# A change to a kernel

A Trainium2 kernel in raw Bass. Each change is traced through the code before it is run; then its result is given, and at the end why.

## The inputs

From the reference program:

~~~python
kernel_name = 'mk_prb_d1_jaxref_r4_4902b3'
_drawn_inputs = setup_inputs
def setup_inputs(seed: int=0):
    np.random.seed(seed)
    _w = jnp.asarray
    def _L0_attn_setup():
        import jax, jax.numpy as jnp
        import numpy as np
        DIM = 256
        H = 16
        HD = DIM // H // 2
        LAMBDA_INIT = 0.8 - 0.6 * float(np.exp(-0.3 * 0))
        EPS = 1e-05
        def _rms_norm(x, w, eps):
            return x * jax.lax.rsqrt(jnp.mean(jnp.square(x), axis=-1, keepdims=True) + eps) * w
        key = jax.random.key(seed)
        ks = jax.random.split(key, 9)
        B, N = (4, 1024)
        return {'x': jax.random.normal(ks[0], (B, N, DIM), jnp.float32), 'w_qkv': jax.random.normal(ks[1], (3 * DIM, DIM), jnp.float32) * 0.02, 'w_proj': jax.random.normal(ks[2], (DIM, DIM), jnp.float32) * 0.02, 'b_proj': jnp.zeros((DIM,), jnp.float32), 'lambda_q1': jax.random.normal(ks[3], (HD,), jnp.float32) * 0.1, 'lambda_k1': jax.random.normal(ks[4], (HD,), jnp.float32) * 0.1, 'lambda_q2': jax.random.normal(ks[5], (HD,), jnp.float32) * 0.1, 'lambda_k2': jax.random.normal(ks[6], (HD,), jnp.float32) * 0.1, 'sub_norm_w': jnp.ones((2 * HD,), jnp.float32)}
    _L0_attn_in = _L0_attn_setup()
    def _L0_ffn_setup():
        import jax, jax.numpy as jnp
        import numpy as np
        B, S, D, E, F = (4, 512, 256, 8, 1024)
        key = jax.random.key(seed)
        k0, k1, k2, k3 = jax.random.split(key, 4)
        x = jax.random.normal(k0, (B, S, D), dtype=jnp.float32)
        wg = jax.random.normal(k1, (D, E), dtype=jnp.float32) * 0.02
        w_gate = jax.random.normal(k2, (E, D, F), dtype=jnp.float32) * 0.02
        w_down = jax.random.normal(k3, (E, F, D), dtype=jnp.float32) * 0.02
        return {'x': x, 'wg': wg, 'w_gate': w_gate, 'w_down': w_down}
    _L0_ffn_in = _L0_ffn_setup()
    _d = {'L0_attn_x': _L0_attn_in['x'], 'L0_attn_w_qkv': _L0_attn_in['w_qkv'], 'L0_attn_w_proj': _L0_attn_in['w_proj'], 'L0_attn_b_proj': _L0_attn_in['b_proj'], 'L0_attn_lambda_q1': _L0_attn_in['lambda_q1'], 'L0_attn_lambda_k1': _L0_attn_in['lambda_k1'], 'L0_attn_lambda_q2': _L0_attn_in['lambda_q2'], 'L0_attn_lambda_k2': _L0_attn_in['lambda_k2'], 'L0_attn_sub_norm_w': _L0_attn_in['sub_norm_w'], 'L0_ffn_wg': _L0_ffn_in['wg'], 'L0_ffn_w_gate': _L0_ffn_in['w_gate'], 'L0_ffn_w_down': _L0_ffn_in['w_down']}
    _x0 = _d['L0_attn_x']
    _d['L0_attn_x'] = jax.random.normal(jax.random.fold_in(jax.random.key(seed), 1), (4, 1024, 256), dtype=_x0.dtype)
    del _x0
    return _d
def setup_inputs(seed=0):
    import zlib
    import numpy as np
    out = dict(_drawn_inputs(seed))
    spreads = {'L0_attn_b_proj': (0.0, 0.1), 'L0_attn_sub_norm_w': (1.0, 0.2)}
    factors = {'L0_attn_lambda_q1': 64.0,
     'L0_attn_lambda_k1': 64.0,
     'L0_attn_lambda_q2': 8.0,
     'L0_attn_lambda_k2': 8.0}
    for name, (base, spread) in spreads.items():
        noise = np.random.default_rng([zlib.crc32(name.encode()), seed]).standard_normal(out[name].shape)
        drawn = base * np.exp(spread * noise) if base else spread * noise
        out[name] = jnp.asarray(drawn.astype(out[name].dtype))
    for name, factor in factors.items():
        out[name] = (out[name] * factor).astype(out[name].dtype)
    return out
~~~

## The kernel

This version passes the check below. Parts that the changes do not touch are left out, as marked.

~~~python
from contextlib import ExitStack
import numpy as np
import concourse.bass as bass
from concourse import mybir
P = 128
F32 = mybir.dt.float32
F32R = mybir.dt.float32r
BF16 = mybir.dt.bfloat16
I32 = mybir.dt.int32
ALU = mybir.AluOpType
ACT = mybir.ActivationFunctionType
AX = mybir.AxisListType
B, N, D = 4, 1024, 256
H, HD = 16, 8
VW = 2 * HD
T = B * N
NT = T // P
TB = N // P
KC = D // P
E, F = 8, 1024
C = 2 * T // E
FC = F // P
G = B * H
NTERM = 6
STACK = NTERM * HD
NEG = 2
# ... lines 27 to 36 left out
KEYS = 64
# ... lines 38 to 42 left out
QUAD = 32
LAMBDA_INIT = 0.8 - 0.6 * float(np.exp(-0.3 * 0))
EPS = 1e-5
SCALE = float(HD) ** -0.5
ROOT_BITS = float(0x5F3759DF)
F32_MAX = float(np.finfo(np.float32).max)
# ... lines 49 to 51 left out
CH = 512
# ... lines 53 to 57 left out
TILES = E * C // P
GROUP = 8
BETWEEN = 18
# ... lines 61 to 66 left out
FIRST_CODE = 134 * 2 ** 7
# ... lines 68 to 70 left out
HALF = 64
SROWS = STACK + NEG
FULL = HALF + SROWS
PIECES = ((0, 25), (25, SROWS), (HALF, HALF + 25), (HALF + 25, FULL))
X_PIECES = 16
def build_program(nc, x, w_qkv_t, w_proj_t, b_proj, lambdas, norm_w, wg, w_gate, w_down, out):
    ctx = ExitStack()
    with ctx:
        def sb(name, shape, dt):
            return ctx.enter_context(nc.sbuf_tensor(name, shape, dt))
        def sem(name):
            return ctx.enter_context(nc.semaphore(name))
        q_stack = nc.dram_tensor("q_stack", (NPART, G, 2, HD, N), BF16, kind="Internal").ap()
        k_stack = nc.dram_tensor("k_stack", (NPART, G, 2, HD, N), BF16, kind="Internal").ap()
# ... lines 85 to 91 stand in the diff
        def at(name, columns, first):
            return nc.alloc_sbuf_tensor_at(name, [P, columns], F32, offset=slab_at + 4 * first)
        def rounded_at(name, columns, first):
            return nc.alloc_sbuf_tensor_at(name, [P, columns], F32R, offset=slab_at + 4 * first)
# ... lines 96 to 111 left out
        v_stage = [slab[:, first:first + V_STAGE].rearrange("p (h t w) -> p h t w", h=H, t=TB)
                   for slab, first in ((arena_v, 2 * W_PART), (arena_v, 2 * W_PART + V_STAGE), (arena_r, 4 * CH))]
        w_ring = [arena[:, 0:4 * W_PART].rearrange("p (w i n) -> p w i n", w=2, i=2) for arena in (arena_v, arena_x)]
        w_parts = [rounded_at(f"w_parts{s}", 4 * W_PART, first)[:, :].rearrange("p (w i n) -> p w i n", w=2, i=2)
                   for s, first in ((0, SLAB_X + SLAB_T), (1, 0))]
# ... lines 117 to 122 left out
        w_qk = sb("w_qk", [P, KC, 2 * D], F32)
        max_qk = [qk_ring[:, k] for k in range(MAX_SLOTS)]
        score_qk = [later_slots[:, k] for k in range(SCORE_SLOTS)]
        w_v_router = sb("w_v_router", [P, KC, D + E], F32)
        w_proj = sb("w_proj", [P, KC, D], F32)
        b_sb = sb("b_sb", [P, D], F32)
# ... lines 129 to 134 left out
        half_factor = sb("half_factor", [P, 2], F32)
        ident = sb("ident", [P, P], F32)
        ident_bf = sb("ident_bf", [P, P], BF16)
# ... lines 138 to 143 stand in the diff
        rstd = sb("rstd", [P, NT], F32)
        logits = sb("logits", [P, NT, E], F32)
        lg_work = sb("lg_work", [P, NT, E], F32)
        lg_rest = sb("lg_rest", [P, NT, E], F32)
        expert_m8 = sb("expert_m8", [P, E], F32)
        token_code = sb("token_code", [P, 2, NT], BF16)
        top = sb("top", [P, 2, NT], F32)
        choice_m8 = sb("choice_m8", [P, 2, NT], F32)
        mask = sb("mask", [P, 2, NT, E], F32)
        mask_bf = sb("mask_bf", [P, 2, NT, E], BF16)
        earlier = sb("earlier", [P, 2, NT + 1, E], BF16)
# ... lines 155 to 158 left out
        loc = sb("loc", [P, 2, NT], F32)
        keep = sb("keep", [P, 2, NT], F32)
        slot = sb("slot", [P, 2, NT], F32)
# ... lines 162 to 168 stand in the diff
        numbers = arena_x[:, 0:2 * W_PART].bitcast(BF16).rearrange("p (n k) -> p n k", n=P)
        low_side = arena_x[:, 2 * W_PART:4 * W_PART].bitcast(BF16).rearrange("p (n k) -> p n k", n=P)
        tile_side = arena_r[:, 4 * CH:8 * CH].bitcast(BF16).rearrange("p (n k) -> p n k", n=TILES)
# ... lines 172 to 174 left out
        rows_out = slabs_r[:, 2, :].rearrange("p (s t d) -> p s t d", s=2, t=4)
# ... lines 176 to 185 left out
        gathered = sb("gathered", [P, 2, 2, D], F32)
# ... lines 187 to 194 left out
        proj_parts = rounded_at("proj_parts", 2 * KC * D, SLAB_X + SLAB_T + SLAB_V + 8 * CH)[:, :].rearrange(
            "p (i k n) -> p i k n", i=2, k=KC)
        banks = ctx.enter_context(nc.psum_tensor("banks", [P, 8, CH], F32))
# ... lines 198 to 200 left out
        OT_BANK = 5
        FIRST_ROWS_BANK, ROWS_BANK = 6, 2
        DOWN_BANK = 6
# ... lines 204 to 209 stand in the diff
        small_in = sem("small_in")
        consts = sem("consts")
        w_proj_ready = sem("w_proj_ready")
# ... lines 213 to 224 left out
        xn_out = sem("xn_out")
        code_step = sem("code_step")
        numbers_ready = sem("numbers_ready")
# ... lines 228 to 233 stand in the diff
        middle_ready = sem("middle_ready")
        parts_ready = sem("parts_ready")
        parts_out = [sem(f"parts_out{i}") for i in range(PARTS)]
# ... lines 237 to 253 left out
        down_psum = sem("down_psum")
        down_copied = sem("down_copied")
        rows_stored = [sem(f"rows_stored{i}") for i in range(2)]
# ... lines 257 to 280 left out
        x_again = [sem(f"x_again{i}") for i in range(B)]
        gather_in = [sem(f"gather_in{i}") for i in range(2)]
        acc_ready = sem("acc_ready")
# ... lines 284 to 298 left out
        ROOT_HEADS = ((0, H), (H, 2 * H), (2 * H, 3 * H), (3 * H, G - 4), (G - 4, G))
# ... lines 300 to 359 left out
        def _(sp):
            w_columns = w_qkv_t.rearrange("(k p) n -> p k n", p=P)
            sp.dma_start(w_v_router[:, :, D:D + E], wg.rearrange("(k p) e -> p k e", p=P)).then_inc(w_v_in, 16)
            for i in range(NT // LN_CHUNK):
# ... lines 364 to 367 left out
                if i == 0:
                    sp.dma_start(w_v_router[:, :, 0:D], w_columns[:, :, 2 * D:3 * D]).then_inc(w_v_in, 16)
            sp.dma_start(w_qk[:], w_columns[:, :, 0:2 * D]).then_inc(w_qk_in, 16)
# ... lines 371 to 374 left out
            def load_gate(e, s):
                sp.dma_start(w_ring[s][:, 0, LO].rearrange("p (k f) -> p k f", k=KC), w_gate[bass.ds(e, 1)].rearrange("e (k p) f -> p (e k) f", p=P)).then_inc(gate_in[s], 16)
# ... lines 377 to 384 left out
            for b in range(B - 1):
                store_rows(b)
            store_v(0)
            store_rows(B - 1)
            load_gate(0, 0)
            for b in range(1, B):
                store_v(b)
            def load_run(g, s, plane, run):
# ... lines 393 to 395 left out
                if plane == 0:
                    rows = q_stack[part:part + 1, g, s].broadcast_to([terms, HD, N])
                else:
                    rows = k_stack[0:terms, g, s]
                sp.dma_start(to, rows).then_inc(max_in[g % MAX_SLOTS], 16)
# ... lines 401 to 413 left out
            def load_score_piece(g, piece):
                k = g % SCORE_SLOTS
                first, last = PIECES[piece]
# ... lines 417 to 420 left out
                sp.dma_start(score_qk[k][first:last], full_stack[g, first:last]).then_inc(score_in[k], 16)
# ... lines 422 to 424 left out
            def neg_rows_in(g):
                k = g % MAX_SLOTS
                sp.wait_ge(neg_turned, g + 1)
                if g < EARLY_HEADS:
                    for s in range(2):
                        rows = max_qk[k][HALF * s + STACK:HALF * s + SROWS, 0, :].rearrange("r (t b i) -> r t b i", b=P // QUAD, i=QUAD)
                        for b in range(P // QUAD):
                            first = QUAD * b + NEG * TB * s
                            sp.dma_start(rows[:, :, b, :], neg_blocks[first:first + NEG * TB, g % 2, :]).then_inc(neg_in[k], 16)
                else:
                    for b in range(P // QUAD):
                        first = HALF * (1 - b // 2) + STACK
                        rows = max_qk[k][first:first + NEG, 0, :].rearrange("r (u b i) -> r u b i", b=2, i=QUAD)
                        sp.dma_start(rows[:, :, b % 2, :], neg_blocks[QUAD * b:QUAD * (b + 1), g % 2, :]).then_inc(neg_in[k], 16)
            def store_piece(g, piece):
                k = g % MAX_SLOTS
                first, last = PIECES[piece]
                if piece == 0:
                    sp.wait_ge(neg_in[k], neg_landed(g))
                sp.dma_start(full_stack[g, first:last], max_qk[k][first:last]).then_inc(full_out[k], 16)
            def load_down(e, s):
                sp.dma_start(w_ring[s][:, 1, LO].rearrange("p (f d) -> p f d", f=FC), w_down[bass.ds(e, 1)].rearrange("e (k p) d -> p (e k) d", p=P)).then_inc(down_in[s], 16)
            def chunk(rows, n):
                return rows[bass.ds(n * CH, CH), :].rearrange("(t p) d -> p t d", p=P)
            for b in range(B):
                for m in range(4):
# ... lines 451 to 454 left out
                    sp.dma_start(stack[:, g0:g0 + H // 2].rearrange("j g s d n -> (g s d) j n"), parts[:, n % PARTS]).then_inc(parts_out[n % PARTS], 16)
                    if n == 2:
                        sp.wait_ge(v_out[0], 32)
# ... lines 458 to 463 stand in the diff
                            sp.wait_ge(parts_out[s], stored_by(s, s))
                    if HEAD_AT <= n < HEAD_AT + 4:
                        load_plane(0, (n - HEAD_AT) // 2, (n - HEAD_AT) % 2)
            for s in range(PARTS):
                sp.wait_ge(parts_out[s], stored_by(4 * B - 1, s))
# ... lines 469 to 471 left out
            def expert_step(n):
# ... lines 473 to 482 left out
                if n < SLOTS:
                    for half in range(2):
                        load_v_half(n, half)
# ... lines 486 to 493 stand in the diff
                    load_down(e + 2, e % 2)
                for h in range(late_heads.start):
                    if join_chunk(h) == n:
                        for piece in range(len(PIECES)):
                            store_piece(h, piece)
            for n in range(2 * E):
                expert_step(n)
            X_TILES = NT // X_PIECES
            def load_x(j):
                tiles = slice(X_TILES * j, X_TILES * (j + 1))
                sp.dma_start(acc[:, tiles, :], x_tiles[:, tiles, :]).then_inc(x_again[j * B // X_PIECES], 16)
            def max_runs(g, h, phase, phases):
                runs = [(s, plane, run) for s in range(2) for plane in range(2) for run in range(len(RUNS))]
                share = len(runs) // len(phases)
                at = phases.index(phase)
                if at == 0:
# ... lines 510 to 515 stand in the diff
                    if neg_turn_step(h) // STEPS + 1 == g and phase == 0:
                        neg_rows_in(h)
                    if store_step(h) == g:
                        if h < G - 4 and 1 <= phase <= 4:
                            store_piece(h, phase - 1)
                        if h >= G - 4 and phase == 1:
                            for piece in range(len(PIECES)):
                                store_piece(h, piece)
                for h in range(SCORE_SLOTS, G):
                    if score_load_step(h) == g:
                        if h < G - 4 and phase >= 4:
                            load_score_piece(h, phase - 4)
                        if h >= G - 4 and phase in (4, 5):
                            for piece in range(2 * (phase - 4), 2 * (phase - 3)):
                                load_score_piece(h, piece)
                if 1 <= g <= G - SLOTS:
                    if phase == 2:
                        sp.wait_ge(pv_done, KG * g)
                        load_v_half(g - 1 + SLOTS, 0)
                    if phase == 3:
                        load_v_half(g - 1 + SLOTS, 1)
                for h in range(late_heads.start):
                    if g == 0 and join_chunk(h) + 1 >= 2 * E and phase < 4:
                        max_runs(g, h + MAX_SLOTS, phase, (0, 1, 2, 3))
# ... lines 540 to 545 stand in the diff
            def attention_step(g):
                for phase in range(PHASES):
                    attention_phase(g, phase)
# ... lines 549 to 551 left out
                sp.wait_ge(y_ready, t + OUT_TILES)
                sp.dma_start(out_tiles[:, t:t + OUT_TILES, :], acc[:, t:t + OUT_TILES, :]).then_inc(stored, 16)
            sp.wait_ge(stored, 16 * NT // OUT_TILES)
# ... lines 555 to 560 stand in the diff
                                    base=0, pattern=[[-1, P]], channel_multiplier=1).then_inc(consts, 1)
            nc.gpsimd.affine_select(out=ident_bf[:], in_=zeros, compare_op=ALU.not_equal, fill=1.0,
                                    base=0, pattern=[[-1, P]], channel_multiplier=1).then_inc(consts, 1)
            nc.gpsimd.affine_select(out=before[:], in_=zeros, compare_op=ALU.is_ge, fill=1.0,
                                    base=0, pattern=[[-1, P]], channel_multiplier=1).then_inc(consts, 1)
            nc.gpsimd.iota(expert_m8[:], pattern=[[1, E]], base=-E, channel_multiplier=0,
                           allow_small_or_imprecise_dtypes=True).then_inc(consts, 1)
# ... lines 568 to 570 left out
            nc.gpsimd.iota(token_code[:, :, 0:1], pattern=[[0, 2], [0, 1]], base=P, channel_multiplier=1,
                           allow_small_or_imprecise_dtypes=True).then_inc(code_step, 1)
            for k in range(5):
# ... lines 574 to 579 stand in the diff
                s = n % 2
                if n >= 2:
                    pool.wait_ge(rows_t_psum, n - 1)
                for t in range(4):
                    nc.gpsimd.indirect_dma_start(
                        out=rows_in[:, s, t, :], out_offset=None, in_=token_rows,
                        in_offset=bass.IndirectOffsetOnAxis(ap=token_i[:, 4 * n + t:4 * n + t + 1], axis=0)).then_inc(rows_in_s[s], 16)
            pool.wait_ge(xn_out, 16 * B)
            pool.wait_ge(xt_psum, KC * NT // 4)
            for i in range(4):
                nc.gpsimd.iota(numbers[:, i * P // 4:(i + 1) * P // 4, :], pattern=[[1, P // 4], [0, 2 * NT]], base=i * P // 4,
                               channel_multiplier=0, allow_small_or_imprecise_dtypes=True).then_inc(numbers_ready, 1)
            pool.wait_ge(map_ready, 1)
            for n in range(2):
                find_rows(n)
            for s in range(PARTS):
                pool.wait_ge(parts_out[s], stored_by(4 * B - 1, s))
            pool.wait_ge(qk_psum, 4 * B)
            def scale_heads(g):
                pool.wait_ge(inv_ready, g + 1)
                nc.gpsimd.tensor_tensor(inv_sum[:], inv_sum[:], half_factor[:].unsqueeze(2).broadcast_to([P, 2, TB]),
                                        ALU.mult).then_inc(lam_applied, 1)
                pool.wait_ge(lam_applied, g + 1)
                nc.gpsimd.tensor_tensor(o_scaled[:], o_turned_sb[:, :, :, 0:VW],
                                        inv_sum[:].unsqueeze(3).broadcast_to([P, 2, TB, VW]), ALU.mult).then_inc(scaled_ready, 1)
                pool.wait_ge(scaled_ready, g + 1)
                nc.gpsimd.tensor_tensor(o_head[:], o_scaled[:, 0], o_scaled[:, 1], ALU.add).then_inc(o_summed, 1)
# ... lines 607 to 609 left out
            def square_sums(g):
# ... lines 611 to 614 left out
                nc.gpsimd.tensor_tensor(o_square[:], head, head, ALU.mult).then_inc(sq_step, 1)
                w, n = VW // 2, 1
                while w > 1:
                    pool.wait_ge(sq_step, 4 * g + n)
                    nc.gpsimd.tensor_tensor(o_square[:, :, 0:w], o_square[:, :, 0:w], o_square[:, :, w:2 * w],
                                            ALU.add).then_inc(sq_step, 1)
                    w, n = w // 2, n + 1
                pool.wait_ge(sq_step, 4 * g + n)
                nc.gpsimd.tensor_tensor(sq_sum[:, TB * g:TB * (g + 1)], o_square[:, :, 0], o_square[:, :, 1],
                                        ALU.add).then_inc(sq_ready, 1)
            def add_bias(t):
# ... lines 626 to 642 stand in the diff
                for c in range(2):
                    pool.wait_ge(pool_step, 2 * u + 1 + c)
                    if c == 0:
                        pool.wait_ge(xb_ready, u + 1)
                    else:
                        pool.wait_ge(acc_ready, 2 * u + 1)
                    nc.gpsimd.tensor_tensor(acc[:, u, :], acc[:, u, :], gathered[:, u % 2, c, :],
                                            ALU.add).then_inc(acc_ready, 1)
            def refine_root(k):
                z, y, step = square[:, root_columns(k)], inv_rms[:, root_columns(k)], newton[:, root_columns(k)]
                pool.wait_ge(estimated, k + 1)
                for i in range(3):
                    a, b = (-0.5, 1.5) if i < 2 else (-0.5 * VW ** 0.5, 1.5 * VW ** 0.5)
                    done = ROOT_STEPS * k + 4 * i
                    nc.gpsimd.tensor_tensor(step, z, y, ALU.mult).then_inc(root_step, 1)
                    pool.wait_ge(root_step, done + 1)
                    nc.gpsimd.tensor_tensor(step, step, y, ALU.mult).then_inc(root_step, 1)
                    pool.wait_ge(root_step, done + 2)
                    nc.gpsimd.tensor_scalar(step, step, a, b, ALU.mult, ALU.add).then_inc(root_step, 1)
                    pool.wait_ge(root_step, done + 3)
                    nc.gpsimd.tensor_tensor(y, y, step, ALU.mult).then_inc(root_step, 1)
                    pool.wait_ge(root_step, done + 4)
                nc.gpsimd.tensor_tensor(y, y, in_range[:, root_columns(k)], ALU.mult).then_inc(root_step, 1)
            def normalize_heads(k):
                first, last = ROOT_HEADS[k]
                heads = att[:, :, first:last, :]
                factors = inv_rms[:, root_columns(k)].rearrange("p (h t) -> p t h", h=last - first)
                pool.wait_ge(root_step, ROOT_STEPS * (k + 1))
                nc.gpsimd.tensor_tensor(heads, heads, factors.unsqueeze(3).broadcast_to([P, TB, last - first, VW]),
                                        ALU.mult).then_inc(normed, 1)
            def split_projection():
# ... lines 674 to 676 left out
                nc.gpsimd.tensor_tensor(proj_parts[:, LO], w_proj[:], proj_parts[:, HI].bitcast(F32), ALU.subtract).then_inc(proj_split, 1)
            def neg_split(g):
# ... lines 679 to 683 left out
                pool.wait_ge(neg_joined, g + 1)
                if g >= 2:
                    pool.wait_ge(neg_turned, g - 1)
# ... lines 687 to 692 stand in the diff
                                        ALU.subtract).then_inc(hidden_ready, 1)
            def next_weights_low(n):
                s, which = 1 - n // 2 % 2, n % 2
                pool.wait_ge(w_high, n + 1)
                nc.gpsimd.tensor_tensor(w_parts[s][:, which, LO], w_ring[s][:, which, LO], w_parts[s][:, which, HI].bitcast(F32),
                                        ALU.subtract).then_inc(w_low, 1)
            for n in range(2 * E):
# ... lines 700 to 702 left out
                    if join_chunk(h) == n:
                        neg_split(h)
                for f in range(2, FC):
# ... lines 706 to 713 stand in the diff
                        neg_split(h)
                if g + 1 in ROOT_AT:
                    refine_root(ROOT_AT.index(g + 1))
                    normalize_heads(ROOT_AT.index(g + 1))
                scale_heads(g)
                square_sums(g)
                t, c = divmod(g, 2)
                if c == 0:
# ... lines 722 to 728 stand in the diff
            normalize_heads(len(ROOT_AT))
            combine(NT - 1)
        @block.scalar
        def _(act):
# ... lines 733 to 736 left out
            def copy_v(n):
# ... lines 738 to 741 left out
                nc.scalar.copy(v_stage[b % 3][:, :, t, 0:VW], banks[:, 4 + n % 4, 0:D].rearrange("p (h w) -> p h w", h=H))
                nc.scalar.copy(logits[:, n, :], banks[:, 4 + n % 4, D:D + E]).then_inc(v_copied, 1)
            act.wait_ge(consts, 9)
            deviation(0)
            for quad in range(NT // 4 + 1):
                if quad % (LN_CHUNK // 4) == 0 and 4 * quad + LN_CHUNK < NT:
                    deviation(4 * quad // LN_CHUNK + 1)
                if quad < NT // 4:
                    for n in range(KC * quad, KC * (quad + 1)):
                        act.wait_ge(xt_psum, n + 1)
                        nc.scalar.copy(xn_t[:, n % KC, quad * CH:(quad + 1) * CH], banks[:, n % 4, :]).then_inc(xt_ready, 1)
# ... lines 753 to 756 left out
            def rows_t_high(n):
                act.wait_ge(rows_t_psum, n + 1)
                for c in range(KC):
                    nc.scalar.copy(rows_parts[:, HI, c, :], banks[:, rows_bank(n) + c, :]).then_inc(rows_high, 1)
            def part1(n):
# ... lines 762 to 765 left out
                nc.scalar.activation(parts[:, s, 0, :], banks[:, qk_bank(n):qk_bank(n) + 2, :].rearrange("p a n -> p (a n)"),
# ... lines 767 to 775 left out
            for n in range(4 * B):
# ... lines 777 to 779 left out
                if n + 1 < 4 * B:
# ... lines 781 to 798 left out
            for n in range(2 * E):
                for f in range(FC):
                    act.wait_ge(gate_psum, FC * n + f + 1)
                    nc.scalar.activation(hidden[:, LO, f, :], banks[:, f % 2, :], ACT.Gelu).then_inc(gelu_done, 1)
                    act.wait_ge(gelu_done, FC * n + f + 3)
                    nc.scalar.copy(hidden_parts[:, HI, f, :], hidden[:, LO, f, :]).then_inc(hidden_high, 1)
                    if n == 0 and f == 1:
                        middle(4 * B - 1)
                if n // 2 + 1 < E:
                    next_weights_high(n)
                if n + 1 < 2 * E:
# ... lines 810 to 812 left out
            def attention_step(g):
                for i in range(STEPS):
# ... lines 815 to 818 left out
                    nc.scalar.activation(probs[:, kg % PSLOTS, qh, :], banks[:, st_bank(STEPS * g + i), :],
# ... lines 820 to 828 left out
        def _(dve):
            chain = [0]
            def link(ins):
                chain[0] += 1
                ins.then_inc(dve_step, 1)
                dve.wait_ge(dve_step, chain[0])
            def mean_variance(i):
# ... lines 836 to 839 left out
                link(last)
                for t in tiles:
                    last = nc.vector.bn_aggr(mean_var[:, t, :], stats[:, t, :])
                link(last)
                var = mean_var[:, LN_CHUNK * i:LN_CHUNK * (i + 1), 1]
                nc.vector.tensor_scalar(var, var, EPS, None, ALU.add).then_inc(var_ready, 1)
            def normalize(i):
                tiles = slice(LN_CHUNK * i, LN_CHUNK * (i + 1))
                dve.wait_ge(std_ready, i + 1)
                link(nc.vector.reciprocal(rstd[:, tiles], std[:, tiles]))
                for t in range(LN_CHUNK * i, LN_CHUNK * (i + 1)):
                    nc.vector.tensor_scalar(xn[:, t, :], xn[:, t, :], mean_var[:, t, 0:1], rstd[:, t:t + 1],
                                            ALU.subtract, ALU.mult).then_inc(xn_ready, 1)
# ... lines 853 to 858 left out
            link(nc.vector.tensor_tensor(lam_prod[:], lam_in[:, 0::2, :], lam_in[:, 1::2, :], ALU.mult))
            nc.vector.tensor_reduce(lam_sum[:], lam_prod[:], AX.X, ALU.add).then_inc(lam_ready, 1)
            for k in range(KC):
                nc.vector.tensor_scalar(w_proj[:, k, :], w_proj[:, k, :], norm_sb[:, 0:1], 1.0 - LAMBDA_INIT,
                                        ALU.mult, ALU.mult).then_inc(w_proj_ready, 1)
            dve.wait_ge(consts, 10)
            def over_experts(ap, tiles):
                return ap.unsqueeze(2).broadcast_to([P, tiles, E])
            m8 = expert_m8[:].unsqueeze(1).broadcast_to([P, GROUP, E])
            def choose(c, lg, tiles):
                work = lg_work[:, tiles, :]
                link(nc.vector.tensor_reduce(top[:, c, tiles], lg, AX.X, ALU.max))
                link(nc.vector.tensor_tensor(work, lg, over_experts(top[:, c, tiles], GROUP), ALU.is_equal))
                link(nc.vector.tensor_tensor(work, work, m8, ALU.mult))
                link(nc.vector.tensor_reduce(choice_m8[:, c, tiles], work, AX.X, ALU.min))
                link(nc.vector.tensor_tensor(mask[:, c, tiles, :], m8, over_experts(choice_m8[:, c, tiles], GROUP), ALU.is_equal))
            for i in range(NT // GROUP):
# ... lines 876 to 878 left out
                link(nc.vector.scalar_tensor_tensor(out=lg_rest[:, tiles, :], in0=mask[:, 0, tiles, :], scalar=-3.0e38,
                                                    in1=logits[:, tiles, :], op0=ALU.mult, op1=ALU.add))
                choose(1, lg_rest[:, tiles, :], tiles)
                link(nc.vector.tensor_copy(mask_bf[:, :, tiles, :], mask[:, :, tiles, :]))
                for t in range(GROUP * i, GROUP * (i + 1)):
                    last = nc.vector.tensor_tensor(earlier[:, :, t + 1, :], earlier[:, :, t, :], mask_bf[:, :, t, :], ALU.add)
                    if t + 1 < NT:
                        link(last)
            last.then_inc(mask_ready, 1)
            link(nc.vector.tensor_tensor(lg_rest[:], logits[:], over_experts(top[:, 0, :], NT), ALU.subtract))
            nc.vector.tensor_tensor(gate_exp[:], top[:, 1, :], top[:, 0, :], ALU.subtract).then_inc(exp_in, 1)
            def split_rest(n):
                s = n % 2
                dve.wait_ge(part1_ready, n + 1)
                nc.vector.scalar_tensor_tensor(out=rest[:, s, :], in0=banks[:, qk_bank(n):qk_bank(n) + 2, :].rearrange("p a n -> p (a n)"),
                                               scalar=SCALE if n % 4 < 2 else 1.0, in1=parts[:, n % PARTS, 0, :],
                                               op0=ALU.mult, op1=ALU.subtract).then_inc(rest_ready, 1)
            def split_low(n):
                dve.wait_ge(middle_ready, n + 1)
                nc.vector.tensor_tensor(parts[:, n % PARTS, 2, :], rest[:, n % 2, :], parts[:, n % PARTS, 1, :],
                                        ALU.subtract).then_inc(parts_ready, 1)
            def find_slots():
                dve.wait_ge(count_psum, 1)
                link(nc.vector.tensor_tensor(where, banks[:, WHERE_BANK, :].rearrange("p (c t e) -> p c t e", c=2, t=NT), mask[:], ALU.mult))
                link(nc.vector.tensor_reduce(loc[:], where, AX.X, ALU.add))
                link(nc.vector.tensor_scalar(keep[:], loc[:], float(C), None, ALU.is_lt))
# ... lines 905 to 911 stand in the diff
                nc.vector.scalar_tensor_tensor(out=low_bf[:], in0=slot_tile[:], scalar=-float(P), in1=slot[:],
                                               op0=ALU.mult, op1=ALU.add)
                link(nc.vector.scalar_tensor_tensor(out=tile_bf[:], in0=slot_tile[:], scalar=1.0, in1=keep[:],
                                                    op0=ALU.add, op1=ALU.mult))
            def over(ap, rows):
                return ap[:].rearrange("p c t -> p (c t)").unsqueeze(1).broadcast_to([P, rows, 2 * NT])
            HALF_S, QUARTER = TILES // 2, P // 4
            def tile_is(h):
                rows = slice(h * HALF_S, (h + 1) * HALF_S)
                nc.vector.tensor_tensor(tile_side[:, rows, :], numbers[:, rows.start + 1:rows.stop + 1, :], over(tile_bf, HALF_S),
# ... lines 922 to 928 stand in the diff
            def low_is(q):
                rows = slice(q * QUARTER, (q + 1) * QUARTER)
                nc.vector.tensor_tensor(low_side[:, rows, :], numbers[:, rows, :], over(low_bf, QUARTER),
# ... lines 932 to 940 stand in the diff
                    nc.vector.tensor_tensor(rows_parts[:, LO, c, :], banks[:, rows_bank(n) + c, :], rows_parts[:, HI, c, :].bitcast(F32),
                                            ALU.subtract).then_inc(rows_t_ready, 1)
            def first_weights_low(which):
                dve.wait_ge(first_high, which + 1)
                nc.vector.tensor_tensor(w_parts[0][:, which, LO], w_ring[0][:, which, LO], w_parts[0][:, which, HI].bitcast(F32),
                                        ALU.subtract).then_inc(first_low, 1)
            for n in range(4 * B):
# ... lines 948 to 964 left out
                if n + 1 < 4 * B:
# ... lines 966 to 970 left out
            def choice_gates():
                dve.wait_ge(exp_out, 3)
                link(nc.vector.tensor_reduce(gate_sum[:], lg_rest[:], AX.X, ALU.add))
                link(nc.vector.reciprocal(gates[:, 0, :], gate_sum[:]))
                link(nc.vector.tensor_tensor(gates[:, 1, :], gate_exp[:], gates[:, 0, :], ALU.mult))
                link(nc.vector.tensor_tensor(gate_sum[:], gates[:, 0, :], gates[:, 1, :], ALU.add))
                link(nc.vector.tensor_scalar(gate_sum[:], gate_sum[:], 1e-9, None, ALU.max))
                link(nc.vector.reciprocal(gate_exp[:], gate_sum[:]))
                for c in range(2):
                    link(nc.vector.tensor_tensor(gates[:, c, :], gates[:, c, :], gate_exp[:], ALU.mult))
                link(nc.vector.tensor_tensor(lam_diff[:], lam_exp[:, 1:2], lam_exp[:, 0:1], ALU.subtract))
                nc.vector.memset(half_factor[:, 0:1], O_DOWN)
                link(nc.vector.tensor_scalar(half_factor[:, 1:2], lam_diff[:], -LAMBDA_INIT, O_DOWN, ALU.add, ALU.mult))
                link(nc.vector.tensor_tensor(gates[:], gates[:], keep[:], ALU.mult))
            def smax(m):
# ... lines 986 to 990 left out
                nc.vector.tensor_reduce(halves[:, :, j // 2], banks[:, smax_bank(m):smax_bank(m) + 2, :],
                                        AX.X, ALU.max, negate=True).then_inc(smax_done, 1)
            def half_max(n):
# ... lines 994 to 997 left out
                nc.vector.tensor_reduce(row_half[:, g % 2, h, u:u + 1], banks[:, half_bank(n), :],
# ... lines 999 to 1013 left out
            def down_sum(n, t):
                bank = DOWN_BANK + t % 2
                dve.wait_ge(down_psum, 4 * n + t + 1)
                nc.vector.tensor_reduce(rows_out[:, n % 2, t, :], banks[:, bank, :].rearrange("p (i d) -> p d i", i=2), AX.X,
                                        ALU.add).then_inc(down_copied, 1)
            def expert_step(n):
                e, s = n // 2, n % 2
                first = BETWEEN * n
# ... lines 1022 to 1024 left out
                for j in range(3):
                    smax(first + j)
                if n == 0:
                    split_low(4 * B - 1)
                for j in range(3, 6):
                    smax(first + j)
                for h in range(late_heads.start):
                    if join_chunk(h) == n:
                        neg_turn(h)
                for j in range(6, 12):
                    smax(first + j)
# ... lines 1036 to 1042 stand in the diff
                down_sum(n, 1)
                down_sum(n, 2)
                for j in range(15, 18):
                    smax(first + j)
# ... lines 1047 to 1052 stand in the diff
            nc.vector.memset(o_columns(), 0.0).then_inc(o_cleared, 1)
            def o_turn(g):
                dve.wait_ge(pv_done, KG * (g + 1))
# ... lines 1056 to 1060 left out
            def estimate_root(k):
# ... lines 1062 to 1064 left out
                link(nc.vector.tensor_scalar(square[:, columns], sq_sum[:, columns], EPS * VW * O_DOWN ** 2, None, ALU.add))
                nc.vector.tensor_scalar(inv_rms[:, columns].bitcast(I32), square[:, columns].bitcast(I32), -0.5, ROOT_BITS,
                                        ALU.mult, ALU.add).then_inc(estimated, 1)
            def add_projected(t):
                dve.wait_ge(acc_ready, 2 * t + 2)
                dve.wait_ge(y_psum, t + 1)
                nc.vector.tensor_tensor(acc[:, t, :], banks[:, Y_BANKS[t % 3], 0:D], acc[:, t, :], ALU.add).then_inc(y_ready, 1)
# ... lines 1072 to 1090 left out
            def tile_low(t):
                dve.wait_ge(ot_copied, t + 1)
                nc.vector.tensor_tensor(o_parts[:, t % OT_SLOTS, LO], ot_bank(t), o_parts[:, t % OT_SLOTS, HI].bitcast(F32),
                                        ALU.subtract).then_inc(ot_ready, 1)
# ... lines 1095 to 1106 left out
        def _(pe):
            pe.wait_ge(consts, 4)
            def v_and_logits(quad):
                for n in range(4 * quad, 4 * quad + 4):
                    if n >= 4:
                        pe.wait_ge(v_copied, n - 3)
                    for c in range(KC):
                        mm = pe.matmul(banks[:, 4 + n % 4, 0:D + E], xn_t[:, c, n * P:(n + 1) * P], w_v_router[:, c, :],
                                       start=(c == 0), stop=(c == KC - 1))
                    mm.then_inc(v_psum, 1)
            for quad in range(NT // 4 + 1):
                if quad < NT // 4:
                    pe.wait_ge(xn_ready, 4 * quad + 4)
                    for n in range(KC * quad, KC * (quad + 1)):
                        if n >= 4:
                            pe.wait_ge(xt_ready, n - 3)
                        for i in range(4):
                            mm = pe.transpose(banks[:, n % 4, i * P:(i + 1) * P],
# ... lines 1125 to 1131 left out
            def count_earlier():
                pe.wait_ge(mask_ready, 1)
                counts = banks[:, WHERE_BANK, :]
                pe.matmul(counts, before[:], mask_bf[:].rearrange("p c t e -> p (c t e)"), start=True, stop=False)
                pe.matmul(counts, ones_bf[:, 0:P], earlier[:, :, 0:NT, :], start=False, stop=False)
                pe.matmul(counts[:, NT * E:2 * NT * E], ones_bf[:, 0:P], earlier[:, 0, NT, :].unsqueeze(1).broadcast_to([P, NT, E]),
                          start=False, stop=True).then_inc(count_psum, 1)
            def map_slots():
                pe.wait_ge(sides_ready, SIDES)
                for k in range(2 * NT):
                    mm = pe.matmul(banks[:, MAP_BANK, 0:TILES], low_side[:, :, k], tile_side[:, :, k],
# ... lines 1143 to 1195 left out
            def smax_matmuls(m):
                g, j = divmod(m, 2 * TB)
                qt, h = j // 2, j % 2
                for s in range(2):
                    rows = slice(HALF * s, HALF * s + STACK)
# ... lines 1201 to 1203 left out
            def half_scores(n):
# ... lines 1205 to 1209 left out
                for c in range(2):
                    for s in range(2):
                        rows = slice(HALF * s, HALF * s + STACK)
# ... lines 1213 to 1217 left out
            def scores_t(g, kg, qh):
                i = 2 * kg + qh
                pe.wait_ge(exp_done, STEPS * g + i + 1)
                for c in range(2):
                    for s in range(2):
                        rows = slice(HALF * s, HALF * s + SROWS)
# ... lines 1224 to 1228 left out
            def pv(g, kg):
# ... lines 1230 to 1233 left out
                for c in range(4):
                    columns = slice(c % 2 * CH // 2, (c % 2 + 1) * CH // 2)
                    for s in range(2):
                        rows = slice(KEYS * s, KEYS * (s + 1))
# ... lines 1238 to 1241 left out
            def down_tile(n, f, t):
# ... lines 1243 to 1246 left out
                if t >= 2 and f == 0:
                    pe.wait_ge(down_copied, 4 * n + t - 1)
# ... lines 1249 to 1253 left out
                if f == FC - 1:
                    mm.then_inc(down_psum, 1)
            def expert_step(n):
                e = n // 2
                if n % 2 == 0:
                    if e == 0:
                        pe.wait_ge(rest_ready, 4 * B - 1)
# ... lines 1261 to 1266 left out
                for f in range(FC):
# ... lines 1268 to 1273 left out
                    if n == 0 and f == 0:
                        pe.wait_ge(rest_ready, 4 * B)
# ... lines 1276 to 1313 left out
            pe.wait_ge(down_copied, 8 * E)
# ... lines 1315 to 1391 left out
~~~

## The check

Each version is built for the chip and then run in the instruction-level simulator with its race detector on. The run must end, and the outputs must be finite and agree with the reference within bounds. A version can fail by a data race, a semaphore race, a deadlock, NaN or inf, wrong values, a read of memory that it has not written, or a refusal by the build. The simulator fills memory that was never written with NaN and refuses most reads of bytes that still belong to an earlier tile.

## Change 1, to the kernel above

~~~diff
--- before.py
+++ after.py
@@ -85,7 +85,7 @@
         full_stack = nc.dram_tensor("full_stack", (G, FULL, 2, N), BF16, kind="Internal").ap()
         v_heads = nc.dram_tensor("v_heads", (G, P, TB, VP), F32, kind="Internal").ap()
         token_rows = nc.dram_tensor("token_rows", (T, D), F32, kind="Internal").ap()
-        expert_rows = nc.dram_tensor("expert_rows", (E * C, D), F32, kind="Internal").ap()
+        chosen_rows = nc.dram_tensor("chosen_rows", (2 * T + E * C, D), F32, kind="Internal").ap()
         SLAB_X, SLAB_T, SLAB_V, SLAB_R = NT * D, KC * T, 2 * W_PART + 2 * H * TB * VP, 3 * 4 * CH
         slab_at = -(-nc.sbuf_base // 32) * 32
         sb("slab", [P, SLAB_X + SLAB_T + SLAB_V + SLAB_R], F32)
@@ -138,6 +138,7 @@
         before = sb("before", [P, P], BF16)
         ones_bf = sb("ones_bf", [P, N], BF16)
         zeros = slabs_r[:, 2, CH:CH + P]
+        no_row = sb("no_row", [P, D], F32)
         stats = sb("stats", [P, NT, 6], F32)
         mean_var = sb("mean_var", [P, NT, 2], F32)
         std = sb("std", [P, NT], F32)
@@ -162,7 +163,9 @@
         slot_tile = sb("slot_tile", [P, 2, NT], F32)
         low_bf = sb("low_bf", [P, 2, NT], BF16)
         tile_bf = sb("tile_bf", [P, 2, NT], BF16)
-        slot_i = sb("slot_i", [P, 2, NT], I32)
+        second = sb("second", [P, TILES], F32)
+        spare = sb("spare", [P, TILES], F32)
+        target_i = sb("target_i", [P, TILES], I32)
         token = sb("token", [P, TILES], F32)
         unused = sb("unused", [P, 1], F32)
         token_i = sb("token_i", [P, TILES], I32)
@@ -204,6 +207,7 @@
         WHERE_BANK, MAP_BANK = 6, 7
         OT_TURN_BANK, Y_BANKS = 2, (0, 7, 5)
         LEAD = 2
+        CLEAR_FROM = 8
         x_in = [sem(f"x_in{i}") for i in range(4)]
         w_v_in = sem("w_v_in")
         w_qk_in = sem("w_qk_in")
@@ -228,6 +232,10 @@
         sides_ready = sem("sides_ready")
         map_psum = sem("map_psum")
         map_ready = sem("map_ready")
+        spare_ready = sem("spare_ready")
+        target_ready = sem("target_ready")
+        no_row_ready = sem("no_row_ready")
+        rows_cleared = sem("rows_cleared")
         qk_psum = sem("qk_psum")
         part1_ready = sem("part1_ready")
         rest_ready = sem("rest_ready")
@@ -458,6 +466,12 @@
                         for s in (1, 2):
                             sp.wait_ge(v_out[s], 16)
                         load_down(0, 0)
+                    if n >= CLEAR_FROM:
+                        rows = 2 * T // (4 * B - CLEAR_FROM)
+                        first = rows * (n - CLEAR_FROM)
+                        sp.wait_ge(no_row_ready, 1)
+                        sp.dma_start(chosen_rows[first:first + rows].rearrange("(j p) d -> p j d", p=P),
+                                     no_row[:].unsqueeze(1).broadcast_to([P, rows // P, D])).then_inc(rows_cleared, 16)
                     if n == HEAD_AT:
                         sp.wait_ge(ones_set, 1)
                         for s in (0, 2):
@@ -486,8 +500,6 @@
                 for h in range(late_heads.start):
                     if join_chunk(h) == n:
                         neg_rows_in(h)
-                sp.wait_ge(down_copied, 4 * n + 4)
-                sp.dma_start(chunk(expert_rows, n), rows_out[:, s]).then_inc(rows_stored[s], 16)
                 if s == 1 and e + 2 < E:
                     sp.wait_ge(down_psum, 4 * n + 4)
                     load_gate(e + 2, e % 2)
@@ -510,6 +522,13 @@
                     free_for_max(h)
                 for s, plane, run in runs[share * at:share * (at + 1)]:
                     load_run(h, s, plane, run)
+            def load_chosen(t):
+                if t == 0:
+                    for s in range(2):
+                        sp.wait_ge(rows_stored[s], 64 * E)
+                if t >= 2:
+                    sp.wait_ge(acc_ready, 2 * (t - 1))
+                sp.dma_start(gathered[:, t % 2], chosen_rows[0:2 * T].rearrange("(c t p) d -> t p c d", c=2, p=P)[t]).then_inc(gather_in[t % 2], 16)
             def attention_phase(g, phase):
                 from_first(sp, st_psum, STEPS * g + STEPS // PHASES * phase)
                 for h in late_heads:
@@ -540,6 +559,8 @@
                 for h in late_heads:
                     if store_step(h) == g and h + MAX_SLOTS < G and phase >= 5:
                         max_runs(g, h + MAX_SLOTS, phase, (5, 6, 7))
+                if g % 2 == 1 and phase == 6:
+                    load_chosen(g // 2)
                 for j in range(X_PIECES):
                     if (g, phase) == ((0, 2 * j) if j < X_PIECES // B else (j, 0)):
                         load_x(j)
@@ -555,6 +576,7 @@
         @block.gpsimd
         def _(pool):
             nc.gpsimd.memset(zeros, 0.0).then_inc(consts, 1)
+            nc.gpsimd.memset(no_row[:], 0.0).then_inc(no_row_ready, 1)
             nc.gpsimd.memset(ones_bf[:], 1.0).then_inc(consts, 1)
             pool.wait_ge(consts, 2)
             nc.gpsimd.affine_select(out=ident[:], in_=zeros, compare_op=ALU.not_equal, fill=1.0,
@@ -574,6 +596,10 @@
                 pool.wait_ge(code_step, k + 1)
                 nc.gpsimd.tensor_scalar(token_code[:, :, 2 ** k:2 ** (k + 1)], token_code[:, :, 0:2 ** k], 2.0 ** 2 ** k, None,
                                         ALU.mult).then_inc(code_step, 1)
+            pool.wait_ge(code_step, 6)
+            nc.gpsimd.tensor_scalar(token_code[:, 1, :], token_code[:, 1, :], 2.0 ** NT, None, ALU.mult).then_inc(code_step, 1)
+            nc.gpsimd.iota(spare[:], pattern=[[P, TILES]], base=2 * T + 1, channel_multiplier=1,
+                           allow_small_or_imprecise_dtypes=True).then_inc(spare_ready, 1)
             for k in range(MAX_SLOTS):
                 nc.gpsimd.memset(max_qk[k], 1.0).then_inc(ones_set, 1)
             def find_rows(n):
@@ -626,17 +652,8 @@
                 if t % TB == 0:
                     pool.wait_ge(x_again[t // TB], 16 * X_PIECES // B)
                 nc.gpsimd.tensor_tensor(acc[:, t, :], acc[:, t, :], b_sb[:], ALU.add).then_inc(xb_ready, 1)
-            def gather(t, c):
-                if t == 0 and c == 0:
-                    for s in range(2):
-                        pool.wait_ge(rows_stored[s], 16 * E)
-                if t >= 2:
-                    pool.wait_ge(acc_ready, 2 * (t - 1))
-                nc.gpsimd.indirect_dma_start(
-                    out=gathered[:, t % 2, c, :], out_offset=None, in_=expert_rows,
-                    in_offset=bass.IndirectOffsetOnAxis(ap=slot_i[:, c, t:t + 1], axis=0)).then_inc(gather_in[t % 2], 16)
             def combine(u):
-                pool.wait_ge(gather_in[u % 2], 32 * (u // 2 + 1))
+                pool.wait_ge(gather_in[u % 2], 16 * (u // 2 + 1))
                 for c in range(2):
                     nc.gpsimd.tensor_scalar(gathered[:, u % 2, c, :], gathered[:, u % 2, c, :],
                                             gates[:, c, u:u + 1], None, ALU.mult).then_inc(pool_step, 1)
@@ -687,6 +704,16 @@
                 nc.gpsimd.tensor_tensor(high, whole, one, ALU.mult).then_inc(neg_ready, 1)
                 pool.wait_ge(neg_ready, 2 * g + 1)
                 nc.gpsimd.tensor_tensor(low, whole, high, ALU.subtract).then_inc(neg_ready, 1)
+            def scatter_rows(n):
+                s = n % 2
+                if n == 0:
+                    pool.wait_ge(target_ready, 1)
+                    pool.wait_ge(rows_cleared, 16 * (4 * B - CLEAR_FROM))
+                for t in range(4):
+                    pool.wait_ge(down_copied, 4 * n + t + 1)
+                    nc.gpsimd.indirect_dma_start(
+                        out=chosen_rows, out_offset=bass.IndirectOffsetOnAxis(ap=target_i[:, 4 * n + t:4 * n + t + 1], axis=0),
+                        in_=rows_out[:, s, t, :], in_offset=None).then_inc(rows_stored[s], 16)
             def hidden_low(n, f):
                 pool.wait_ge(hidden_high, FC * n + f + 1)
                 nc.gpsimd.tensor_tensor(hidden_parts[:, LO, f, :], hidden[:, LO, f, :], hidden_parts[:, HI, f, :].bitcast(F32),
@@ -706,8 +733,11 @@
                     hidden_low(n, f)
                 if n // 2 + 1 < E:
                     next_weights_low(n)
+                if n > 0:
+                    scatter_rows(n - 1)
                 if n + 2 < 2 * E:
                     find_rows(n + 2)
+            scatter_rows(2 * E - 1)
             for g in range(G):
                 for h in late_heads:
                     if (g == 0 or invert_step(g - 1) < join_step(h)) and join_step(h) <= invert_step(g):
@@ -722,7 +752,6 @@
                     if t > 0:
                         combine(t - 1)
                     add_bias(t)
-                gather(t, c)
                 if g == PROJ_SPLIT_AT:
                     split_projection()
             refine_root(len(ROOT_AT))
@@ -905,7 +934,6 @@
                 link(nc.vector.tensor_scalar(loc[:], loc[:], float(C - 1), None, ALU.min))
                 link(nc.vector.tensor_scalar(slot[:], choice_m8[:], float(E), float(C), ALU.add, ALU.mult))
                 link(nc.vector.tensor_tensor(slot[:], slot[:], loc[:], ALU.add))
-                nc.vector.tensor_copy(slot_i[:], slot[:])
                 link(nc.vector.tensor_scalar(slot_tile[:], slot[:], 0.5 - P / 2, 1.0 / P, ALU.add, ALU.mult))
                 link(nc.vector.tensor_scalar(slot_tile[:], slot_tile[:], TO_INTEGER, None, ALU.add))
                 link(nc.vector.tensor_scalar(slot_tile[:], slot_tile[:], TO_INTEGER, None, ALU.subtract))
@@ -922,7 +950,7 @@
                                         ALU.is_equal).then_inc(sides_ready, 1)
             def tile_tokens(h):
                 rows = slice(h * HALF_S, (h + 1) * HALF_S)
-                dve.wait_ge(code_step, 6)
+                dve.wait_ge(code_step, 7)
                 dve.wait_ge(sides_ready, 6)
                 nc.vector.tensor_tensor(tile_side[:, rows, :], tile_side[:, rows, :], over(token_code, HALF_S),
                                         ALU.mult).then_inc(sides_ready, 1)
@@ -932,9 +960,17 @@
                                         ALU.is_equal).then_inc(sides_ready, 1)
             def find_tokens():
                 dve.wait_ge(map_psum, 1)
-                link(nc.vector.tensor_scalar(token[:], banks[:, MAP_BANK, 0:TILES].bitcast(I32), FIRST_CODE * 2.0 ** 16, 2.0 ** -16,
+                link(nc.vector.tensor_scalar(token[:], banks[:, MAP_BANK, 0:TILES].bitcast(I32), (FIRST_CODE - 1) * 2.0 ** 16, 2.0 ** -16,
                                              ALU.max, ALU.mult))
-                nc.vector.tensor_scalar(token_i[:], token[:], -float(FIRST_CODE), None, ALU.add).then_inc(map_ready, 1)
+                link(nc.vector.tensor_scalar(token[:], token[:], -float(FIRST_CODE), None, ALU.add))
+                link(nc.vector.tensor_scalar(second[:], token[:], float(T), float(T), ALU.is_ge, ALU.mult))
+                nc.vector.scalar_tensor_tensor(out=token_i[:], in0=token[:], scalar=0.0, in1=second[:],
+                                               op0=ALU.max, op1=ALU.subtract).then_inc(map_ready, 1)
+            def find_targets():
+                dve.wait_ge(spare_ready, 1)
+                link(nc.vector.scalar_tensor_tensor(out=spare[:], in0=token[:], scalar=0.0, in1=spare[:],
+                                                    op0=ALU.is_lt, op1=ALU.mult))
+                nc.vector.tensor_tensor(target_i[:], token[:], spare[:], ALU.add).then_inc(target_ready, 1)
             def rows_t_low(n):
                 for c in range(KC):
                     dve.wait_ge(rows_high, KC * n + c + 1)
@@ -1036,7 +1072,7 @@
                 if n + 1 < 2 * E:
                     rows_t_low(n + 1)
                 if n >= 2:
-                    dve.wait_ge(rows_stored[s], 16 * e)
+                    dve.wait_ge(rows_stored[s], 64 * e)
                 down_sum(n, 0)
                 for j in range(12, 15):
                     smax(first + j)
@@ -1047,6 +1083,7 @@
                 down_sum(n, 3)
                 if n == 0:
                     choice_gates()
+                    find_targets()
             for n in range(2 * E):
                 expert_step(n)
             dve.wait_ge(down_copied, 8 * E)
~~~

### Trace

1. Hunks in order.
- DRAM `expert_rows` (E*C rows) becomes `chosen_rows` (2T+E*C = 16384 rows).
- New SBUF `no_row` [P,256] F32; new `second`, `spare`, `target_i` [P,64]; `slot_i` removed.
- `CLEAR_FROM = 8`; semaphores `spare_ready`, `target_ready`, `no_row_ready`, `rows_cleared`.
- SP: zero stores into `chosen_rows`; the store of `rows_out` and its `down_copied` wait removed; `load_chosen(t)` added at odd g, phase 6.
- Pool: memset of `no_row`; seventh `token_code` step; iota `spare`; `gather` removed; `combine` waits 16 per load; `scatter_rows` added.
- DVE: `slot_i` copy removed; `code_step` wait 7; `find_tokens` reworked; `find_targets` added; `rows_stored` wait 64*e.

2. Token code. `token_code` column t holds (128+p)*2^t, so its bf16 bits are (134+t)*128+p. Pool waits `code_step` 6 (one iota, five multiplies), then scales row c=1 by 2^32. The exponent field goes up by 32, the code by 4096 = T. The largest field is 134+63 = 197, below 255, so nothing overflows. Low seven mantissa bits are kept. DVE now waits for 7, which is exactly the new total. The VectorE page gives fp32 arithmetic for integer inputs, exact only below 2^24 in general. Is the bitcast read exact near 1.1e9? The low 16 bits are zero and the upper part is under 2^15, so yes. The floor (17152-1)*2^16 is exact too.

3. `find_tokens`. Empty slots read 0, are raised to code 17151, and become token -1. First choice gives 0..4095, second 4096..8191. `second` is 0 or 4096. `token_i` = max(token,0) - second gives 0 for empty slots and the token otherwise. Each producer is wrapped in `link`, which waits on `dve_step`. That answers the VectorE warning that its DRAIN does not make read-after-write safe. Only the final write is unlinked, and it carries `map_ready`, which Pool waits for.

4. `find_targets`. `spare` = 8193+128*tile+p, written by Pool before `spare_ready`. DVE waits for 1. For token -1 the target is 8192+128*tile+p; last is 8192+63*128+127 = 16383, inside 16384 rows. Otherwise the target is c*4096+t*128+p. All targets are distinct: each kept choice owns one slot and each empty slot its own spare row. The DMA page demands unique indices within one scatter; this holds within and across scatters. `token` is not rewritten in between.

5. Data mapping. The old chunk view placed `rows_out[p,t]` at slot row n*512+t*128+p; the scatter uses `target_i[:, 4n+t]` for the same partition. `load_chosen` reads "(c t p) d -> t p c d", row c*4096+t*128+p, into `gathered[:, t%2]` of shape [P,2,256]. Shapes and rows agree. Dropped choices read rows nobody scattered. Are they ever written? The clearing covers 0..8191, and `gates` are multiplied by `keep`, so 0*0 results.

6. Clearing. n = 8..15, rows = 8192/8 = 1024, first = 0, 1024, ..., 7168. Source and destination are both [128,8,256]. SP waits `no_row_ready` 1, set by Pool's memset before its loop. Eight increments of 16 give 128, and `scatter_rows(0)` waits 16*8 = 128. This is the full total, so the DMA page's warning about intermediate values does not bite. Scatters come after all clears.

7. Scatter handshake. scatter(n-1) runs in Pool trip n. Trip 1: scatter(0) waits `target_ready`, then `down_copied` 1..4; four DMAs give `rows_stored[0]` = 64. DVE step 2 waits 64*1; step 3 waits `rows_stored[1]` 64 from scatter(1), issued in Pool trip 2; step 15 waits 64*7 = 448, the seven scatters of odd n up to 13. Each wait equals the whole outstanding total on that slot, so partial increments cannot satisfy it. Final is 64*8 = 512 per slot, which SP waits for at t=0.

8. Is there a cycle? DVE step n needs scatter(n-2), in Pool trip n-1 behind `hidden_low(n-1, f)`. That needs gate work of step n-1 and possibly `down_copied` of step n-1, whose DVE step needs scatter(n-3), one trip earlier. Scatter(n-1) in trip n needs DVE step n-1 complete, including `rows_t_low(n)`, whose rows were issued by `find_rows(n)` in Pool trip n-2. `find_rows(n+2)` now stands behind scatter(n-1), and nothing in step n-1 uses it. The chain descends, so no cycle closes among printed lines.

9. `load_chosen` ring. t=0 at g=1 and t=31 at g=63. For t>=2 it waits `acc_ready` 2(t-1), reached when `combine(t-2)` ends. t=15 waits 28; combine(13) gives 2*13+2 = 28. `combine(u)` waits 16*(u//2+1): u=0 16, u=2 32, u=31 256, one DMA per visit. Can SP block what it waits for? At g=2t+1 it waits for Pool work at g=2t-2, three heads back, whose score and v loads were issued before. No circle is seen.

10. Waits lost with `gather`. Pool formerly waited on both `rows_stored` before its later work. `proj_parts` begins at offset 8*CH of slab R, the first 1024 columns of `rows_out`, so s=0. Does `split_projection` overwrite it while scatter(14) still reads? Pool now has that order through `combine(0)` at g=2: it waits `gather_in[0]`, whose DMA followed SP's `rows_stored` waits. This closes if `PROJ_SPLIT_AT` is at least 2, or if its left-out lines wait. The constant is not printed. A first projection needs heads 0..15, so a split at g of 0 or 1 is not required by its use.

11. Waits lost with the SP store. `down_copied` 4n+4 also held later SP work. `load_gate` keeps its own `down_psum` 4n+4. After n=15 come the writes of `load_x(0)` into `acc` at (0,0), behind `from_first(sp, st_psum, 0)`. PE waits `down_copied` 64 after its expert loop, and attention scores follow, so a wait for even one `st_psum` restores the order. Both the body of `from_first` and the placement of `acc` are left out. Later phases wait for positive counts and are ordered.

12. Operand rules and space. An indirect DMA from Pool is the engine the Trainium skill's DMA page assigns. Both sides are F32, with no cast. HWDGE copies have 128 partitions outermost and few descriptors. `zeros` shares slab R with `rows_out`, but its readers finish under `consts` long before. Net SBUF growth is 1024+768-256 = 1536 bytes; the total cannot be formed.

13. Concurrent scatters name the tensor `chosen_rows` with nothing between them. Step 4 shows disjoint rows, so no bytes collide; clears precede by `rows_cleared` and reads follow by `rows_stored`.

14. Weighing. No printed line gives a certain fault. The riskiest new access is the scatter into `chosen_rows` read back by `load_chosen`, closed by `sp.wait_ge(rows_stored[s], 64 * E)`. The residue is a possible race from the two lost waits in steps 10 and 11, both depending on left-out lines. The forecast is a pass.

Verdict before the run: it passes the check (chance of passing: 69 in 100).

### Result

The version failed with a data race.

~~~text
RaceCondition: Single-core race (core 0)
WRITE(arena_x_49) without proper synchronization with prior op READ(w_parts1_55) which is PE instruction #2640, but this WRITE is only synchronized with PE instructions through #2637. The current op is SDMA packets on HWDGE queue of SP (qSPDynamicHW) engines 0,1,2,3,4,5,6,7,8,9,10,11,12,13,14,15 (#502 on engine 0).
Prior Instruction I-20232 :  PE Matmult out=[dt.float32@banks_set+512:[[4096, 128], [1, 512]]] in=[dt.float32r@rows_parts_56_set+1024:[[2048, 128], [1, 512]], dt.float32r@w_parts1_55_set+384:[[8192, 128], [1, 128]]] start_tensor_calc=False stop_tensor_calc=False tile_size=(128, 128) tile_position=(0, 0) 
Current Instruction I-668 :  SP DMACopy out=[dt.float32@arena_x_49_set:[[8192, 128], [256, 2], [1, 256]]] in=[dt.float32@x_in_set:[[256, 128], [32768, 2], [1, 256]]] queue=qSPDynamicHW mode=Copy oob_is_err=True cce_op=AluOpType.bypass single_packet=False ant_dge_precooked=True  update:S[x_again0]+=16
~~~

## Trying a fix

Step 11: `load_x(0)` (`x_again0`) overwrites `arena_x`, whose bytes are `w_parts1`. PE #2640 still reads them; SP is ordered only through #2637. Restoring `down_copied` at `4 * n + 4` keeps every former order. Step 10's lost Pool wait on `rows_stored` is mended too.

~~~diff
--- before.py
+++ after.py
@@ -501,4 +501,5 @@
                     if join_chunk(h) == n:
                         neg_rows_in(h)
+                sp.wait_ge(down_copied, 4 * n + 4)
                 if s == 1 and e + 2 < E:
                     sp.wait_ge(down_psum, 4 * n + 4)
@@ -739,4 +740,6 @@
                     find_rows(n + 2)
             scatter_rows(2 * E - 1)
+            for s in range(2):
+                pool.wait_ge(rows_stored[s], 64 * E)
             for g in range(G):
                 for h in late_heads:
~~~

At n = 15 SP waits for `down_copied` 64, which follows all expert matmuls. DVE step n already needed Pool trip n-1 through `rows_t_low(n + 1)` up to step 14, so the restored wait should close no cycle. Pool's wait for 512 per slot follows the eight scatters that supply it. No space is added. A left-out write over `rows_out`, or a race report on the indirect scatters, remains the main risk. Chance of passing: 77 in 100.

The patched version passed the check.

The run confirms that the first Pool-and-SP patch passes the check; it was not run on a chip. The SP wait cures the fault but stands in all 16 steps; by the printed code, one wait for 64 after SP's expert loop would order the reported load after every expert matmul. Left-out lines may hold other loads that lean on the wait inside the loop. SP gives up running ahead of the down sums. "keeps every former order" is too wide, since stores on Pool's queue keep no ring order with SP's DMAs. The Pool wait rests on left-out lines and was not tested alone.

## Why change 1 failed

The rule, from the message and the code, is that the overwrite must be ordered after the last read. Before the change, 64 `down_copied` counts, each behind its `down_psum`, held SP until every expert matmul had finished; afterwards the last printed `down_psum` wait in that loop asked for 48, at n = 11. The Trainium skill's overview page calls unsynchronised access to one memory a real hazard, so a chip is exposed; no chip run shows it.

The trace in hindsight. Step 11 met the place and did not follow it through. It says "a wait for even one `st_psum` restores the order", yet the printed argument `STEPS * g + STEPS // PHASES * phase` is 0 at (0, 0). The body of `from_first` is left out, but if it waits for that count it demands no score matmul, and the reported race agrees. It left the overlap open, though `w_parts` at `(1, 0)` starts the slab and `SLAB_X = NT * D` is exactly the size of `acc`. Those lines made a race the likelier reading. Step 14 then said that no printed line gives a certain fault and forecast a pass.

Step 10's suspicion, `proj_parts` over `rows_out`, was never reported by the check. The patched version closes it with Pool's wait on `rows_stored`, so its passing does not show whether that wait was needed. The counts in steps 6, 7, 9 and 12 hold on recount: 128, 64 per scatter round, 28, and 1536 bytes.

To carry over. When a store is moved to another queue and its wait goes with it, find every later access that was ordered by that wait, directly or through another engine's semaphore, including accesses to aliased memory. Check that a remaining wait still orders each one, and evaluate its count at the first trip; a wait for at least 0 orders nothing.
